# A change to a kernel

A Trainium2 kernel in raw Bass. Each change is traced through the code before it is run; then its result is given, and at the end why.

## The inputs

The reference program's inputs, by name, type and shape:

~~~text
x: float32 [6250, 128]
src: int32 [106250]
dst: int32 [106250]
edge_attr_64: float32 [106250, 64]
L0_gnn_W1: float32 [3, 128, 256]
L0_gnn_b1: float32 [3, 256]
L0_gnn_gamma: float32 [3, 256]
L0_gnn_beta: float32 [3, 256]
L0_gnn_W2: float32 [3, 256, 128]
L0_gnn_b2: float32 [3, 128]
L1_gnn_nw0: float32 [64, 128]
L1_gnn_ew0: float32 [64, 64]
L1_gnn_fnw0: float32 [128, 128]
L1_gnn_fnb0: float32 [128]
L1_gnn_few0: float32 [128, 128]
L1_gnn_feb0: float32 [128]
L1_gnn_g0: float32 [128]
L1_gnn_b0: float32 [128]
L1_gnn_nw1: float32 [64, 128]
L1_gnn_ew1: float32 [64, 128]
L1_gnn_fnw1: float32 [128, 128]
L1_gnn_fnb1: float32 [128]
L1_gnn_few1: float32 [128, 128]
L1_gnn_feb1: float32 [128]
L1_gnn_g1: float32 [128]
L1_gnn_b1: float32 [128]
L1_gnn_nw2: float32 [64, 128]
L1_gnn_ew2: float32 [64, 128]
L1_gnn_fnw2: float32 [128, 128]
L1_gnn_fnb2: float32 [128]
L1_gnn_few2: float32 [128, 128]
L1_gnn_feb2: float32 [128]
L1_gnn_g2: float32 [128]
L1_gnn_b2: float32 [128]
~~~

## The kernel

This version passes the check below. Parts that the changes do not touch are left out, as marked.

~~~python
from contextlib import ExitStack
import concourse.bass as bass
from concourse import mybir
F32, I32, BF16 = mybir.dt.float32, mybir.dt.int32, mybir.dt.bfloat16
ALU = mybir.AluOpType
ACT = mybir.ActivationFunctionType
AX = mybir.AxisListType.X
N, E, D, DE, HID, HALF = 6250, 106250, 128, 64, 256, 64
ROW = D + HALF
L = 3
P = 128
TILE = 125
SPLIT = TILE // 16 * 16
CH = 250
NCH = N // CH
J = 4
GE = P * J
NG = -(-E // GE)
LAST = E - (NG - 1) * GE
W = P // 3
NP = N + W
GT = NG // 2
RING = 8
# ... lines 24 to 29 stand in the diff
        self.base, self.off = base, off
    def __sub__(self, lag):
        return At(self.base, self.off - lag)
    def inside(self, n):
        return self.base is not None or 0 <= self.off < n
    def times(self, m, c=0):
        return self.off * m + c if self.base is None else self.base * m + (self.off * m + c)
def pipeline(e, n, unroll, peel, tail, body):
    end = peel + (n - peel - 1) // unroll * unroll
    for i in range(peel):
        body(At(None, i))
    with e.Fori(peel, end, unroll) as base:
        base = e.bass.s_assert_within(base, peel, end - unroll,
                                      skip_runtime_bounds_check_because="the loop counts by its step")
        for u in range(unroll):
            body(At(base, u))
    for i in range(end, n + tail):
        body(At(None, i))
def wait(e, sem, i, m=1, c=None):
    v = i.times(m, m if c is None else c)
    if not isinstance(v, int) or v > 0:
        e.wait_ge(sem, v)
def gnn_kernel(nc, a, out):
    with ExitStack() as ctx:
        def sb(name, shape, dt=F32):
            return ctx.enter_context(nc.sbuf_tensor(name, shape, dt))
# ... lines 56 to 67 left out
        acc = sb("acc", [P, 2, NP])
        hid = acc
# ... lines 70 to 80 left out
        onehot = sb("onehot", [P, RING, J, P])
# ... lines 82 to 90 left out
        shifts = sb("shifts", [1, NG], I32)
# ... lines 92 to 95 left out
        row_i, row_f = ([slot[0:GT, 2 * t + h, 0:GE] for h in range(2)] for t in (1, 2))
        relw = [slot[0:GT, 6, h * GE // 2:(h + 1) * GE // 2].bitcast(BF16) for h in range(2)]
        ident = sb("ident", [P, P])
        iota_w = sb("iota_w", [P, W])
# ... lines 100 to 106 stand in the diff
        sh = sb("sh", [P, 2 * NCH])
        cmax = sb("cmax", [P, NCH])
        small = sb("small", [P, 16])
        row = sb("row", [1, 2, NG])
        xmax = sb("xmax", [P, 2 * NCH])
        negc = sb("negc", [P, 1])
        flag = sb("flag", [1, 1], I32)
        params = sb("params", [P, 7 + 2 * HID])
        b1, gam, bet, b2 = params[:, 0:2], params[:, 2:4], params[:, 4:6], params[:, 6:7]
        W1 = params[:, 7:7 + HID]
        W2 = params[:, 7 + HID:7 + 2 * HID].rearrange("p (h m) -> p h m", h=2)
        vecs = sb("vecs", [P, 4 * L])
        ps = [ctx.enter_context(nc.psum_tensor(f"ps{i}", [P, 512], F32)) for i in range(8)]
        def cols(i):
            return bass.ds(i.times(CH), CH) if not isinstance(i.times(CH), int) else slice(i.off * CH, (i.off + 1) * CH)
# ... lines 122 to 128 left out
        def pair(k, width=CH):
# ... lines 130 to 143 left out
        def setup_pool(e, S):
            e.memset(ident[:, :], 1.0).then_inc(S("const"), 1)
            e.wait_ge(S("const"), 1)
            e.affine_select(out=ident[:, :], in_=ident[:, :], compare_op=ALU.is_equal, fill=0.0, base=0,
                            pattern=[[-1, P]], channel_multiplier=1).then_inc(S("const"), 1)
            e.iota(iota_w[:, :], pattern=[[1, W]], base=0, channel_multiplier=0,
                   allow_small_or_imprecise_dtypes=True).then_inc(S("const"), 1)
# ... lines 151 to 156 stand in the diff
            e.wait_ge(S("zeros"), 3)
        def setup_dve(e, S):
            def then(ins):
                ins.then_inc(S("v"), 1)
# ... lines 161 to 167 stand in the diff
            then(e.tensor_tensor(iota_p[:, :], iota_t[:, 0:1], iota_t[:, 3:4], ALU.add))
            e.wait_ge(S("indices"), 16 * 4)
            for h in range(2):
                e.tensor_copy(row_f[h], row_i[h].bitcast(I32)).then_inc(S("row_f"), 1)
            e.tensor_copy(rel[:, :, :], dst_i).then_inc(S("rel"), 1)
            then(e.tensor_copy(start_f, start_i))
            e.wait_ge(S("row_f"), 2)
            for h in range(2):
                then(e.tensor_copy(small[0:GT, h:h + 1], row_f[h][:, 0:1]))
                e.tensor_scalar(relw[h], row_f[h], small[0:GT, h:h + 1], None, ALU.subtract).then_inc(S("relw"), 1)
            e.wait_ge(S("rel"), 1)
            then(e.tensor_tensor(rel[:, :, :], rel[:, :, :],
                                 start_f.rearrange("p (g o) -> p g o", o=1).broadcast_to([P, NG, J]), ALU.subtract))
            flat = rel[:, :, :].rearrange("p g j -> p (g j)")
            then(e.tensor_reduce(small[:, 2:3], flat, AX, ALU.max))
            then(e.tensor_reduce(small[:, 3:4], flat, AX, ALU.min))
            then(e.tensor_scalar(small[:, 3:4], small[:, 3:4], -float(W), None, ALU.mult))
            then(e.tensor_reduce(small[:, 8:9], small[:, 2:4], AX, ALU.max))
            e.sem_inc(S("worst"), 1)
            e.wait_ge(S("starts"), 16)
# ... lines 188 to 197 stand in the diff
                g = vecs[:, 4 * l + 2:4 * l + 3]
                then(e.tensor_scalar(g, g, (1.0 + EPS) ** -0.5, None, ALU.mult))
        def shift_pe(e, S):
            e.wait_ge(S("max_col"), 1)
            e.transpose(ps[2][0:1, 0:P], small[:, 11:12], ident[:, :]).then_inc(S("max_row"), 1)
            e.wait_ge(S("max_one"), 1)
            e.matmul(ps[3][:, 0:1], ones[:, :], small[0:1, 12:13], start=True, stop=True).then_inc(S("max_all"), 1)
        def shift_dve(e, S):
            e.tensor_reduce(small[:, 11:12], cmax[:, :], AX, ALU.max).then_inc(S("max_col"), 1)
            shift_rest(e, S)
        def shift_rest(e, S):
            e.wait_ge(S("max_row"), 1)
            e.tensor_reduce(small[0:1, 12:13], ps[2][0:1, 0:P], AX, ALU.max).then_inc(S("max_one"), 1)
            e.wait_ge(S("max_all"), 1)
            e.tensor_scalar(negc[:, :], ps[3][:, 0:1], -1.0, None, ALU.mult).then_inc(S("shift"), 1)
            e.tensor_scalar(small[0:1, 10:11], small[0:1, 12:13], RANGE, small[0:1, 10:11], ALU.is_gt, ALU.max).then_inc(S("shift"), 1)
            e.wait_ge(S("shift"), 2)
            e.tensor_copy(flag[0:1, 0:1], small[0:1, 10:11]).then_inc(S("shift"), 1)
        SHIFT = "max_col max_row max_one max_all shift".split()
        def row_stats(e, S, rows, i, t=None):
# ... lines 218 to 224 left out
            def then(ins):
                v[0] += 1
                ins.then_inc(S("scale"), 1)
                e.wait_ge(S("scale"), v[0])
# ... lines 229 to 259 left out
        def setup_phase():
            TILES = 2 * NCH
            PART = TILES // 5
# ... lines 263 to 290 left out
            def dve(e, S):
                for k in range(5):
                    at = slice(k * PART, (k + 1) * PART)
                    e.wait_ge(S(f"x{k}"), 32)
# ... lines 295 to 302 stand in the diff
                e.tensor_tensor(xmax[0:TILE, :], xmax[0:TILE, :], sc[0:TILE, :], ALU.mult).then_inc(S("xmax"), 1)
                e.wait_ge(S("xmax"), 6)
                e.tensor_tensor(xmax[0:TILE, :], xmax[0:TILE, :], sh[0:TILE, :], ALU.add).then_inc(S("xmax"), 1)
                e.wait_ge(S("xmax"), 7)
# ... lines 307 to 312 stand in the diff
                    e.wait_ge(S("turn"), i + 1)
                    e.tensor_copy(in_order(xT[:, i * STEP * TILE:i * STEP * TILE + n]), by_node(ps[4 + i % 4][:, 0:n])).then_inc(S("xT"), 1)
            def act(e, S):
                for k in range(5):
                    at = slice(k * PART, (k + 1) * PART)
                    by_sixteens(e, x_rows[:, at, :], a["x"][:, k * PART * D:(k + 1) * PART * D].rearrange("p (t d) -> p t d", d=D), S(f"x{k}"))
                row_roots(e, S)
                for i in range(STEPS):
                    if i >= 4:
                        e.wait_ge(S("turn"), i - 3)
                        e.wait_ge(S(TABLE[i % 4]), 32 * (i // 4))
                    for k, t in enumerate(tiles(i)):
                        ins = e.activation(hrow[i % 4][:, k, :], x_rows[:, t, :], ACT.Relu, bias=sh[0:TILE, t:t + 1],
# ... lines 326 to 336 stand in the diff
                    for k in range(len(tiles(i))):
                        ins = e.transpose(ps[4 + i % 4][:, k * TILE:(k + 1) * TILE], hrow[i % 4][:, k, :], ident[0:TILE, 0:TILE])
                    ins.then_inc(S("turn"), 1)
            names = ("zeros indices starts src weights vecs row_f rel relw rel_out const worst worst_row v x0 x1 x2 x3 x4 xmax "
                     "stats var root scale norm h turn xT").split() + TABLE + SHIFT
# ... lines 342 to 344 left out
        def node_general(who, e, S):
            if who == "dve":
                def step(i):
                    q = acc[:, 0, cols(i)]
                    e.reciprocal(q, acc[:, 0, cols(i)]).then_inc(S("quot"), 1)
                    wait(e, S("quot"), i, 3, 1)
                    e.tensor_tensor(q, q, acc[:, 1, cols(i)], ALU.mult).then_inc(S("quot"), 1)
                    wait(e, S("quot"), i, 3, 2)
                    e.tensor_tensor(q, q, xT[:, cols(i)], ALU.add).then_inc(S("quot"), 1)
# ... lines 354 to 358 left out
        def relay(sweeps):
            def part(who, e, S):
                before = 1
                if who == "dve":
                    e.sem_inc(S("baton"), 1)
                for turns in sweeps:
                    def lap(g):
                        for k, (owner, step) in enumerate(turns):
                            if owner == who:
                                e.wait_ge(S("baton"), g.times(len(turns), k + before))
                                begin(e, S)
                                step(e, S, g)
                                begin(e, S)
                                e.drain()
                                e.sem_inc(S("baton"), 1)
                    with e.Fori(0, NG - 1, 1) as base:
                        lap(At(base, 0))
                    lap(At(None, NG - 1))
                    before += len(turns) * NG
                e.wait_ge(S("baton"), before)
                e.drain()
# ... lines 380 to 382 left out
        def bias(l, k):
# ... lines 384 to 392 left out
        def all_gather(name, jobs):
            def step(e, S, g):
# ... lines 395 to 400 left out
                e.wait_ge(S("gather_all_" + name), g.times(m, m))
# ... lines 402 to 404 left out
        def take_destinations(name):
            def step(e, S, g):
                e.dma_start(drow[:, :], a["dst_pad"][one(g), :]).then_inc(S(name), 16)
                e.wait_ge(S(name), g.times(16, 16))
            return step
        def turn_rows(bank, rows, width=P):
# ... lines 411 to 414 left out
        def few0_of(e, bank, t, e0T):
            to = bank[:, :].rearrange("p (h t a q) -> p t h a q", h=2, t=2, a=2)[:, t, :, :, :]
            return e.matmul(to, few0_e[t][:, :], e0T.rearrange("p (h a) q -> p h a q", a=2), start=True, stop=True)
        def edges_general(attr, term):
            m, ex_m, exps = work[:, 0, :], work[:, 1:3, :], work[:, 1, :]
            eaT = work[:, 3, 0:2 * P]
            e0T = work[0:HALF, 5, :]
            er = ring[:, 1, :, 2 * D:2 * D + HALF]
            term_out = spare[:, 0, :]
# ... lines 424 to 437 left out
            def load_attr(e, S, g):
                e.dma_start(eaT, a["edge_attr"][one(g), :, :].rearrange("o p q -> (o p) q")).then_inc(S("all_ea"), 16)
                e.wait_ge(S("all_ea"), g.times(16, 16))
# ... lines 441 to 449 left out
            def few_e0(e, S, g):
# ... lines 451 to 454 left out
            def store_term(e, S, g):
                e.dma_start(e0_few[one(g), :, :].rearrange("o p q -> (o p) q"), term_out).then_inc(S("all_term"), 16)
                e.wait_ge(S("all_term"), g.times(16, 16))
# ... lines 458 to 475 left out
            def part(who, e, S):
                if who == "dve":
                    e.memset(greatest, 0.0)
                    e.memset(acc[:, 0, :], TINY)
                    e.memset(acc[:, 1, :], 0.0)
                    e.drain()
                passes(who, e, S)
                node_general(who, e, S)
            return part
        def edge_layers_general():
            X, A, T = work[:, 0, :], work[:, 1, :], work[:, 2, :]
            own, other = ring[:, 0, :, :], ring[:, 1, :, 0:ROW]
            dst_f = small[:, 0:J]
            def load_dst(e, S, g):
                e.dma_start(dst_cols[:, 0:J].rearrange("p (o j) -> p o j", o=1),
                            a["dst_pad"][one(g), :].rearrange("o (p j) -> p o j", j=J)).then_inc(S("all_cols"), 16)
                e.wait_ge(S("all_cols"), g.times(16, 16))
# ... lines 493 to 498 left out
            def load_term(e, S, g):
                e.dma_start(X, e0_few[one(g), :, :].rearrange("o p q -> (o p) q")).then_inc(S("all_term"), 16)
                e.wait_ge(S("all_term"), g.times(16, 16))
# ... lines 502 to 539 left out
        def gathers(e, S, i, table, dst, tag):
            s = i.off % RING
            wait(e, S("idx"), i)
# ... lines 543 to 549 left out
        def first_indices(e, S):
            for g in range(RING):
                e.activation(idx_ring[:, g, :], src_idx[:, g, :], ACT.Copy).then_inc(S("idx"), 1)
        def next_indices(e, S, i):
            if i.base is not None or i.off + RING < NG:
                e.activation(idx_ring[:, i.off % RING, :].rearrange("p (o j) -> p o j", o=1),
                             src_idx[:, bass.ds(i.times(1, RING), 1), :], ACT.Copy).then_inc(S("idx"), 1)
        def make_onehot(e, i, onehot=onehot):
            g = bass.ds(i.times(1), 1)
            to = rel[:, g, :].rearrange("p o j -> p (o j)").rearrange("p (j o) -> p j o", o=1).broadcast_to([P, J, W])
            at = iota_w[:, :].rearrange("p (o w) -> p o w", o=1).broadcast_to([P, J, W])
            return e.tensor_tensor(onehot[:, i.off % RING, :, 0:W], to, at, ALU.is_equal)
        def window_start(e, i):
            return e.value_load(starts[0:1, bass.ds(i.times(1), 1)], min_val=0, max_val=N - 1)
# ... lines 564 to 575 stand in the diff
            def attributes_used(e, S, k):
                if attr:
                    wait(e, S("e0"), k)
                else:
                    wait(e, S("sums"), k)
            def sync(e, S):
                e.dma_start(params[:, :], a["params"][layer, :, :]).then_inc(S("params"), 16)
                if both:
                    def step(i):
                        if i.inside(NG):
                            attributes_used(e, S, i - 4)
                            begin(e, S)
                            at = slice(i.off, i.off + 1) if i.base is None else bass.ds(i.times(1), 1)
                            e.dma_start(eaT[i.off % 4], a["edge_attr"][at, :, :].rearrange("o p q -> (o p) q")
                                        ).then_inc(S(f"ea{i.off % 4}"), 16)
                        if term and (i - 6).inside(NG):
                            k = i - 6
                            wait(e, S("term"), k)
                            begin(e, S)
                            dst = e0_few[bass.ds(k.times(1), 1), :, :].rearrange("o p q -> (o p) q")
                            e.dma_start(dst, term_out[k.off % 4]).then_inc(S(f"term_out{k.off % 4}"), 16)
                    pipeline(e, NG, RING, RING, 6, step)
                    if term:
                        for s in range(4):
                            e.wait_ge(S(f"term_out{s}"), 16 * (NG // 4))
                e.wait_ge(S("params"), 16)
            def pool(e, S):
                def step(i):
                    summed(e, S, i - RING)
                    gathers(e, S, i, msg_table, msg, layer)
                pipeline(e, NG, RING, RING, 0, step)
            def act(e, S):
                first_indices(e, S)
                e.activation(acc[:, 0, 0:N], xT, ACT.Copy).then_inc(S("kept"), 1)
                def step(i):
                    if i.inside(NG):
                        gathered(e, S, i, layer)
# ... lines 613 to 624 stand in the diff
                    if attr:
                        for h in range(J // 2):
                            ins = e.matmul(bank[:, c0 + h * P:c0 + (h + 1) * P], eaT[k.off % 4][:, h * P:(h + 1) * P],
                                           ew0_pair[:, :], start=True, stop=True)
                        return ins
                    return e.matmul(bank[:, c0:c0 + 2 * P], ew0_pair[:, :], eaT[k.off % 4], start=True, stop=True)
                def node_sums(k, bank):
                    s = k.off % RING
                    wait(e, S("mexp"), k)
                    wait(e, S("onehot"), k)
                    for n, rows in enumerate((ex, msg)):
                        for j in range(J):
                            ins = e.matmul(bank[:, n * P:(n + 1) * P], rows[:, s, j, :], onehot[:, s, j, :],
                                           start=(j == 0), stop=(j == J - 1))
                    return ins
                def step(i):
                    if not both and i.inside(NG):
# ... lines 642 to 651 stand in the diff
                        node_sums(k, bank)
                        wait(e, S("er"), k)
                        for j in range(J):
                            ins = e.matmul(bank[0:HALF, 2 * P:3 * P], er[k.off % RING][:, j, :], onehot[:, k.off % RING, j, :],
                                           start=(j == 0), stop=(j == J - 1))
                        ins.then_inc(S("sums"), 1)
# ... lines 658 to 666 stand in the diff
                        wait(e, S("e0T"), i - banks)
                        wait(e, S("acc"), i - lead - banks)
                        if i.inside(NG):
                            ins = attributes(i, bank, 2 * P)
# ... lines 671 to 677 stand in the diff
                    e.memset(t[:, 1, :], 0.0).then_inc(S("zero"), 1)
                e.wait_ge(S("zero"), 8)
                def onehot_of(i):
                    summed(e, S, i - RING)
                    make_onehot(e, i).then_inc(S("onehot"), 1)
# ... lines 683 to 689 stand in the diff
                        onehot_of(i)
                        if attr:
                            e0_by_edge(i)
                    if i.inside(NG):
                        s = i.off % RING
                        wait(e, S("exp"), i)
                        e.scalar_tensor_tensor(out=msg[:, s, :, :], in0=msg[:, s, :, :], scalar=EPS_MSG,
                                               in1=ex[:, s, :, :], op0=ALU.add, op1=ALU.mult).then_inc(S("mexp"), 1)
                    if (i - late).inside(NG):
# ... lines 699 to 701 left out
                        wait(e, S("acc"), k - 1)
                        new = ps[(k.off + lead) % banks][:, 0:2 * P].rearrange("p (k w) -> p k w", k=2)[:, :, 0:W]
                        e.tensor_tensor(sums[k.off % 4][:, :, 0:W], sums[(k.off - 1) % 4][:, :, bass.ds(by, W)], new,
                                        ALU.add).then_inc(S("acc"), 1)
                        if attr:
# ... lines 707 to 709 left out
                            e.tensor_tensor(place, place, ps[k.off % banks][0:HALF, 2 * P:2 * P + W], ALU.add).then_inc(S("agg0"), 1)
                    if term and i.inside(NG):
                        wait(e, S("sums"), i)
                        wait(e, S("few_e0"), i - RING)
                        e.tensor_scalar(er[i.off % RING], ps[i.off % banks][:, 2 * P:4 * P].rearrange("p (j c) -> p j c", j=J), 0.0,
                                        None, ALU.max).then_inc(S("e0T"), 1)
# ... lines 716 to 719 left out
                    if (i - late).inside(NG):
                        k = i - late
                        wait(e, S("acc"), k)
                        e.reciprocal(aggr[k.off % 4], sums[k.off % 4][:, 0, 0:W]).then_inc(S("over"), 1)
                    if (i - late - 1).inside(NG):
# ... lines 725 to 727 left out
                        wait(e, S("acc"), k)
                        e.tensor_tensor(t, t, sums[k.off % 4][:, 1, 0:W], ALU.mult).then_inc(S("quot"), 1)
                    if (i - late - 2).inside(NG):
                        k = i - late - 2
                        w = window_start(e, k)
                        if k.base is None and k.off == 0:
                            e.wait_ge(S("kept"), 1)
                        wait(e, S("quot"), k)
# ... lines 736 to 744 stand in the diff
                e.wait_ge(S("params"), 16)
            general = general_part(edges_general(attr, term))
# ... lines 747 to 753 stand in the diff
            def pool(e, S):
                if last:
                    return
                def step(i):
                    wait(e, S("x_new"), i)
                    begin(e, S)
# ... lines 760 to 782 stand in the diff
                e.wait_ge(S("root"), 1)
                then(e.reciprocal(sc[:, 0:2], sc[:, 0:2]))
                then(e.tensor_tensor(sc[:, 0:2], sc[:, 0:2], gam[:, :], ALU.mult))
                then(e.tensor_tensor(sh[:, 0:2], mean, sc[:, 0:2], ALU.mult))
                then(e.tensor_tensor(sh[:, 0:2], bet[:, :], sh[:, 0:2], ALU.subtract))
                e.sem_inc(S("norm"), 1)
                def out_rows(i):
                    if i.inside(NCH):
# ... lines 791 to 796 left out
                        e.tensor_scalar(b, ps[i.off % 4][:, 0:CH], b2[:, :], 0.0, ALU.add, ALU.max).then_inc(S("x_new"), 1)
# ... lines 798 to 803 left out
                    if last and (i - 2).inside(NCH):
                        k = i - 2
                        at = slice(2 * k.off, 2 * k.off + 2) if k.base is None else bass.ds(k.times(2), 2)
# ... lines 807 to 814 left out
                    if not last and (i - 1).inside(NCH):
                        k = i - 1
                        wait(e, S("x_new"), k)
                        c = slice(k.off, k.off + 1) if k.base is None else bass.ds(k.times(1), 1)
                        e.tensor_reduce(cmax[:, c], xc[k.off % 4], AX, ALU.max).then_inc(S("cmax"), 1)
                if last:
                    e.wait_ge(S("x_in"), 32)
                pipeline(e, NCH, 4, 8, 3 if last else 2, out_rows)
                if not last:
# ... lines 824 to 836 stand in the diff
                def out_rows(i):
                    if i.inside(NCH):
                        wait(e, S("W2"), i - 4)
                        for h in range(2):
                            ins = e.activation(hr[i.off % 4][:, h, :], hid[:, h, cols(i)], ACT.Relu,
                                               bias=sh[:, h:h + 1], scale=sc[:, h:h + 1])
# ... lines 843 to 855 stand in the diff
                        wait(e, S("x_new"), i - 4)
                        for h in range(2):
                            ins = e.matmul(ps[i.off % 4][:, 0:CH], W2[:, h, :], hr[i.off % 4][:, h, :],
# ... lines 859 to 871 left out
            def sync(e, S):
# ... lines 873 to 886 left out
                    by_sixteens(e, rows_of(msg_table, i), hrow[i.off % 4], S(TABLE[i.off % 4]))
                pipeline(e, NCH, 4, 4, 0, step)
                stores(e, S, TABLE, NCH)
# ... lines 890 to 896 stand in the diff
            nrow = [ring[0:TILE, 4 + b, 2, 0:2 * D].rearrange("p (k d) -> p k d", k=2) for b in range(4)]
            hrow = [ring[0:TILE, 4 + b, 0:2, 0:ROW] for b in range(4)]
            xc = [work[:, 0, b * 256:b * 256 + CH] for b in range(2)]
            x1 = [work[:, 1 + b // 2, b % 2 * 256:b % 2 * 256 + CH] for b in range(4)]
            parts = [slot[0:TILE, b, 0:3 * ROW].bitcast(BF16).rearrange("p (k q d) -> p k q d", k=2, q=3) for b in range(4)]
            rest = [spare[0:TILE, b, 0:2 * ROW].rearrange("p (k d) -> p k d", k=2) for b in range(2)]
            zero = spare[0:W, 2, 0:3 * ROW // 2].bitcast(BF16)
            def pe(e, S):
                def step(i):
# ... lines 906 to 913 left out
                    if (i - 2).inside(NCH):
# ... lines 915 to 917 left out
                        e.matmul(ps[2 + k.off % 2][:, 0:CH], lin["nw0"][:, :], xc[k.off % 2], start=True, stop=True).then_inc(S("nw0"), 1)
                    if (i - 3).inside(NCH):
# ... lines 920 to 922 left out
                        e.matmul(ps[4][:, 0:CH], lin["fnw0"][:, :], Z0[:, cols(k)], start=True, stop=True).then_inc(S("fnw0"), 1)
                    if (i - 5).inside(NCH):
# ... lines 925 to 927 left out
                        e.matmul(ps[5][:, 0:CH], nw1_pair[:, :], x1[k.off % 4], start=True, stop=True).then_inc(S("nw1"), 1)
# ... lines 929 to 938 left out
            def act(e, S):
                row_roots(e, S)
                def step(i):
# ... lines 942 to 944 left out
                    if (i - 2).inside(NCH):
                        k = i - 2
                        wait(e, S("nw0"), k)
                        e.activation(Z0[HALF:P, cols(k)], ps[2 + k.off % 2][HALF:P, 0:CH], ACT.Relu).then_inc(S("h0"), 1)
                    if (i - 3).inside(NCH):
# ... lines 950 to 952 left out
                        e.activation(x1[k.off % 4], ps[4][:, 0:CH], ACT.Relu, bias=bias(0, 0)).then_inc(S("y"), 1)
                    if (i - 5).inside(NCH):
                        k = i - 5
                        wait(e, S("nw1"), k)
                        e.activation(Z1[HALF:P, cols(k)], ps[5][HALF:P, 0:CH], ACT.Relu).then_inc(S("h1"), 1)
                pipeline(e, NCH, 4, 8, 5, step)
            def dve(e, S):
                e.memset(zero, 0.0).then_inc(S("zero"), 1)
                row_scales(e, S)
                def step(i):
                    if (i - 1).inside(NCH):
# ... lines 964 to 966 left out
                        e.tensor_copy(in_order(xc[k.off % 2]), by_node(ps[k.off % 2][:, 0:CH])).then_inc(S("xc"), 1)
                    if (i - 4).inside(NCH):
                        k = i - 4
                        wait(e, S("y"), k)
                        e.tensor_scalar(x1[k.off % 4], x1[k.off % 4], bias(0, 2), bias(0, 3), ALU.mult, ALU.add).then_inc(S("x1"), 1)
                    if (i - 6).inside(NCH):
# ... lines 973 to 985 left out
                        e.tensor_tensor(rest[b % 2], hrow[b], parts[b][:, :, 0, :], ALU.subtract).then_inc(S("high"), 1)
                pipeline(e, NCH, 4, 12, 6, step)
            def pool(e, S):
                def step(i):
                    b = i.off % 4
                    begin(e, S)
                    e.memset(Z1[0:HALF, cols(i)], 0.0).then_inc(S("z"), 1)
                    e.memset(Z2[:, cols(i)], 0.0).then_inc(S("z"), 1)
# ... lines 994 to 999 left out
                    e.tensor_tensor(parts[b][:, :, 2, :], rest[b % 2], parts[b][:, :, 1, :], ALU.subtract).then_inc(S("low"), 1)
                for i in range(NCH):
                    step(At(None, i))
                e.memset(Z1[0:HALF, N:NP], 0.0).then_inc(S("z"), 1)
                e.memset(Z2[:, N:NP], 0.0).then_inc(S("z"), 1)
                e.wait_ge(S("z"), 2 * NCH + 2)
            def sync(e, S):
                e.wait_ge(S("zero"), 1)
                e.dma_start(h_parts[N:NP, :, :].rearrange("r k d -> r (k d)"), zero).then_inc(S("zeros"), 16)
# ... lines 1009 to 1026 left out
        def edge_layers_phase():
# ... lines 1028 to 1030 left out
            left = xT_all[:, RING * GE:(RING + 1) * GE].rearrange("p (j c) -> p j c", j=J)
# ... lines 1032 to 1035 left out
            def sync(e, S):
                def step(i):
                    if i.inside(NG):
# ... lines 1039 to 1043 left out
                        at = bass.ds(i.times(1), 1)
# ... lines 1045 to 1047 left out
                        for q in range(3):
                            e.dma_start(window[q * W:(q + 1) * W, s, :], h_parts[bass.ds(w, W), q, :]).then_inc(S(f"window{s}"), 16)
                        e.dma_start(X1[s], e0_few[at, :, :].rearrange("o p q -> (o p) q")).then_inc(S(f"term{s}"), 16)
# ... lines 1051 to 1063 left out
            def pe(e, S):
                def step(i):
# ... lines 1066 to 1080 left out
                    if (i - 2).inside(NG):
# ... lines 1082 to 1084 left out
                        turn(e, S, k, ps[3 + k.off % 2], D, HALF, D).then_inc(S("turn2"), 1)
# ... lines 1086 to 1098 left out
                    if (i - 7).inside(NG):
# ... lines 1100 to 1103 left out
                        wait(e, S("onehot"), k)
# ... lines 1105 to 1110 left out
            def act(e, S):
                first_indices(e, S)
                def by_edge(k, bank, c0, name):
                    return e.activation(ring[:, k.off % RING, :, c0:c0 + HALF],
                                        bank[:, :].rearrange("p (j c) -> p j c", j=J)[:, :, 0:HALF], ACT.Relu).then_inc(S(name), 1)
                def step(i):
                    if i.inside(NG):
# ... lines 1118 to 1121 left out
                        e.activation(A[i.off % 2], X1[i.off % RING], ACT.Relu, bias=bias(0, 1)).then_inc(S("A"), 1)
# ... lines 1123 to 1125 left out
                    if (i - 6).inside(NG):
                        k = i - 6
                        wait(e, S("left"), k)
                        e.activation(parts[k.off % 2][1], left, ACT.Copy).then_inc(S("mid"), 1)
                    if (i - 5).inside(NG):
# ... lines 1131 to 1133 left out
                        e.activation(parts[k.off % 2][0], ring[:, k.off % RING, :, ROW:ROW + D], ACT.Copy).then_inc(S("high"), 1)
                    if (i - 3).inside(NG):
# ... lines 1136 to 1138 left out
                        e.activation(C[k.off % 2], ps[5][:, :], ACT.Relu, bias=bias(1, 1)).then_inc(S("C"), 1)
# ... lines 1140 to 1143 left out
            def dve(e, S):
# ... lines 1145 to 1149 left out
                def step(i):
# ... lines 1151 to 1154 left out
                    if i.inside(NG):
                        s = i.off % RING
                        wait(e, S("turn1"), i)
                        wait(e, S(f"term{s}"), i, 2, 16 - 2 * s)
# ... lines 1159 to 1164 left out
                    if (i - 8).inside(NG):
# ... lines 1166 to 1169 left out
                        for half, Z in ((slice(0, HALF), Z1), (slice(HALF, P), Z2)):
                            place = Z[half, bass.ds(w, W)]
                            e.tensor_tensor(place, place, ps[7][half, 0:W], ALU.add).then_inc(S("agg"), 1)
                    if (i - 4).inside(NG):
                        k = i - 4
                        wait(e, S("sums"), k - RING)
                        make_onehot(e, k, onehot_b).then_inc(S("onehot"), 1)
                    if (i - 6).inside(NG):
                        k = i - 6
                        wait(e, S("mid"), k)
                        e.tensor_tensor(parts[k.off % 2][2], left, parts[k.off % 2][1], ALU.subtract).then_inc(S("low"), 1)
                    if (i - 5).inside(NG):
# ... lines 1182 to 1184 left out
                        e.tensor_tensor(left, ring[:, k.off % RING, :, ROW:ROW + D], parts[k.off % 2][0],
                                        ALU.subtract).then_inc(S("left"), 1)
# ... lines 1187 to 1192 left out
        def output_phase():
# ... lines 1194 to 1198 left out
            def pe(e, S):
                def step(i):
                    if i.inside(NCH):
                        wait(e, S("y"), i - 2)
                        e.matmul(ps[i.off % 2][:, 0:CH], lin["fnw1"][:, :], Z1[:, cols(i)], start=True, stop=True).then_inc(S("fnw1"), 1)
                    if (i - 1).inside(NCH):
# ... lines 1205 to 1207 left out
                        e.matmul(ps[2 + k.off % 2][0:HALF, 0:CH], lin["nw2"][:, 0:HALF], y[k.off % 2], start=True, stop=True).then_inc(S("nw2"), 1)
# ... lines 1209 to 1272 left out
        for made in ((hidden_phase(),) * 2, edge_layers_phase(), (output_phase(),) * 2):
# ... lines 1274 to 1280 left out
            def S(name):
                if name.startswith("gather"):
                    if name not in gather_sems:
                        gather_sems[name] = sem(name)
                    return gather_sems[name]
                return shared[turn][used.index(name)]
            return S
        block = ctx.enter_context(nc.Block())
        def program(e, who):
# ... lines 1290 to 1297 left out
            def run(list_of_phases):
                for name, used, parts in list_of_phases:
                    if who == "sync" and done:
                        last, turn = done[-1]
# ... lines 1302 to 1329 left out
def laid_out(x, np):
# ... lines 1331 to 1353 left out
    return dict(
# ... lines 1355 to 1360 left out
        params=np.concatenate([halves(x["L0_gnn_b1"]), halves(x["L0_gnn_gamma"]), halves(x["L0_gnn_beta"]),
# ... lines 1362 to 1377 left out
~~~

## The check

Each version is built for the chip and then run in the instruction-level simulator with its race detector on. The run must end, and the outputs must be finite and agree with the reference within bounds. A version can fail by a data race, a semaphore race, a deadlock, NaN or inf, wrong values, a read of memory that it has not written, or a refusal by the build. The simulator fills memory that was never written with NaN and refuses most reads of bytes that still belong to an earlier tile. The race detector takes semaphore waits and drains, with what follows from them, as order. Queue order serves between TensorE's matmuls and transposes, except in the row-tile case below; on another engine it does not order a compute instruction's write after an earlier compute instruction's read, whatever the distance. It also counts as data races, when nothing orders them, two engines on one PSUM bank and 32-partition quadrant, reads included; two matmuls from different row tiles of one tiling mode into one bank and quadrant; and two Pool instructions in which different Q7 cores both read or both write the same 16 partitions, the cores being counted from each operand's start partition. A wait on an engine's compute instruction covers its earlier compute instructions. Most reads of SBUF or PSUM bytes last written under another tensor's name are refused, padding included.

## Change 1, to the kernel above

~~~diff
--- before.py
+++ after.py
@@ -24,6 +24,11 @@
 EPS_MSG, EPS = 1e-7, 1e-5
 TINY = 1e-37
 RANGE = 60.0
+HC = 31 * RING
+BEHIND = 3 * RING
+DONE = RING + 9
+NHC = (NG - BEHIND) // RING
+REST = (N - NHC * HC) // 3
 MATS = ["nw0", "few1", "fnw0", "fnw1", "fnw2", "nw2", "nw1", "ew0", "ew1", "ew2", "few0_e0", "few0_e1", "few0_h"]
 class At:
     def __init__(self, base, off):
@@ -100,7 +105,9 @@
         iota_p = sb("iota_p", [P, 1])
         iota_t = sb("iota_t", [P, 4])
         ones = sb("ones", [1, P])
-        stat = sb("stat", [P, 2, NCH, 6])
+        stat = sb("stat", [P, 2, (NHC + 3) * RING])
+        stat6 = sb("stat6", [P, 2, NHC + 3, 6])
+        ends = sb("ends", [1, NHC])
         mv = sb("mv", [P, 3, 2 * NCH])
         rstat = slot[0:TILE, 7, 0:2 * NCH * 6].rearrange("p (t s) -> p t s", s=6)
         sc = sb("sc", [P, 2 * NCH])
@@ -151,6 +158,8 @@
             e.iota(iota_t[:, 0:1], pattern=[[0, 1]], base=0, channel_multiplier=1,
                    allow_small_or_imprecise_dtypes=True).then_inc(S("const"), 1)
             e.memset(ones[:, :], 1.0).then_inc(S("const"), 1)
+            e.iota(ends[:, :], pattern=[[HC, NHC]], base=HC, channel_multiplier=0,
+                   allow_small_or_imprecise_dtypes=True).then_inc(S("const"), 1)
             e.memset(xT_all[:, N:NP], 0.0).then_inc(S("zeros"), 1)
             e.memset(Z0[:, :], 0.0).then_inc(S("zeros"), 1)
             e.memset(onehot[:, :, :, :], 0.0).then_inc(S("zeros"), 1)
@@ -161,7 +170,7 @@
                 then.n += 1
                 e.wait_ge(S("v"), then.n)
             then.n = 0
-            e.wait_ge(S("const"), 5)
+            e.wait_ge(S("const"), 6)
             then(e.tensor_scalar(iota_t[:, 1:2], iota_t[:, 0:1], float(W), -float(W), ALU.is_ge, ALU.mult))
             then(e.tensor_scalar(iota_t[:, 2:3], iota_t[:, 0:1], 2.0 * W, -float(W), ALU.is_ge, ALU.mult))
             then(e.tensor_tensor(iota_t[:, 3:4], iota_t[:, 1:2], iota_t[:, 2:3], ALU.add))
@@ -188,10 +197,16 @@
             then(e.tensor_copy(row[:, 0, :], starts[:, :]))
             then(e.memset(row[:, 1, :], 0.0))
             then(e.tensor_tensor(row[:, 1, 1:NG], row[:, 0, 1:NG], row[:, 0, 0:NG - 1], ALU.subtract))
+            then(e.tensor_reduce(small[0:1, 13:14], row[:, 1, :], AX, ALU.min))
+            then(e.tensor_scalar(small[0:1, 13:14], small[0:1, 13:14], -float(W), None, ALU.mult))
+            then(e.tensor_tensor(ends[:, :], ends[:, :], row[:, 0, DONE + 1:DONE + 1 + NHC * RING:RING], ALU.subtract))
+            then(e.tensor_reduce(small[0:1, 14:15], ends[:, :], AX, ALU.max))
+            then(e.tensor_scalar(small[0:1, 14:15], small[0:1, 14:15], float(W), None, ALU.mult))
             then(e.tensor_scalar(row[:, 1, :], row[:, 1, :], float(W), 0.0, ALU.min, ALU.max))
             then(e.tensor_copy(shifts[:, :], row[:, 1, :]))
             e.wait_ge(S("worst_row"), 1)
-            then(e.tensor_reduce(small[0:1, 9:10], ps[0][0:1, 0:P], AX, ALU.max))
+            then(e.tensor_reduce(small[0:1, 15:16], ps[0][0:1, 0:P], AX, ALU.max))
+            then(e.tensor_reduce(small[0:1, 9:10], small[0:1, 13:16], AX, ALU.max))
             then(e.tensor_scalar(small[0:1, 10:11], small[0:1, 9:10], float(W), None, ALU.is_ge))
             e.wait_ge(S("vecs"), 16)
             for l in range(L):
@@ -295,8 +310,6 @@
                     e.tensor_reduce(xmax[0:TILE, at], x_rows[:, at, :], AX, ALU.max).then_inc(S("xmax"), 1)
                     for t in range(k * PART, (k + 1) * PART):
                         e.bn_stats(rstat[:, t, :], x_rows[:, t, :]).then_inc(S("stats"), 1)
-                    if k == 0:
-                        setup_dve(e, S)
                 e.wait_ge(S("stats"), TILES)
                 row_scales(e, S)
                 e.wait_ge(S("xmax"), 5)
@@ -307,6 +320,7 @@
                 e.memset(small[:, 11:12], 0.0).then_inc(S("xmax"), 1)
                 e.wait_ge(S("xmax"), 8)
                 e.tensor_reduce(small[0:TILE, 11:12], xmax[0:TILE, :], AX, ALU.max).then_inc(S("max_col"), 1)
+                setup_dve(e, S)
                 shift_rest(e, S)
                 for i in range(STEPS):
                     n = len(tiles(i)) * TILE
@@ -326,11 +340,12 @@
                                            scale=sc[0:TILE, t:t + 1])
                     ins.then_inc(S("h"), 1)
             def pe(e, S):
-                e.wait_ge(S("const"), 5)
-                e.wait_ge(S("worst"), 1)
-                e.transpose(ps[0][0:1, 0:P], small[:, 8:9], ident[:, :]).then_inc(S("worst_row"), 1)
-                shift_pe(e, S)
+                e.wait_ge(S("const"), 6)
                 for i in range(STEPS):
+                    if i == 4:
+                        e.wait_ge(S("worst"), 1)
+                        e.transpose(ps[0][0:1, 0:P], small[:, 8:9], ident[:, :]).then_inc(S("worst_row"), 1)
+                        shift_pe(e, S)
                     e.wait_ge(S("h"), i + 1)
                     if i >= 4:
                         e.wait_ge(S("xT"), i - 3)
@@ -564,12 +579,17 @@
         def edges_phase(layer):
             attr, term = layer == 0, layer == 1
             both = attr or term
-            lead, banks, late = (0, 4, 3) if attr else (3, 4, 3) if term else (0, 8, 7)
+            lead, banks, late = 3 if term else 0, 4, 3
             eaT = [work[:, s, 0:2 * P] for s in range(4)]
             er = [ring[:, s, :, 2 * D:2 * D + HALF] for s in range(RING)]
             term_out = [spare[:, b, :] for b in range(4)]
             sums = [work[:, s, 256:256 + 4 * W].rearrange("p (k w) -> p k w", k=2) for s in range(4)]
             aggr = [work[:, s, 256 + 4 * W:256 + 5 * W] for s in range(4)]
+            def chunk(t, at=0):
+                t = t - at
+                return t - BEHIND if t.off % RING == 0 and (t.base is not None or 0 <= t.off - BEHIND < NHC * RING) else None
+            def part(c):
+                return slice(c.times(31), c.times(31) + HC) if c.base is None else bass.ds(c.times(31), HC)
             def summed(e, S, k):
                 if k.base is not None or k.off >= 0:
                     wait(e, S("sums"), k, 1, 1 + lead)
@@ -613,12 +633,18 @@
                         e.activation(ex[:, i.off % RING, :, :], msg[:, i.off % RING, :, :], ACT.Exp,
                                      bias=negc[:, :]).then_inc(S("exp"), 1)
                         next_indices(e, S, i)
-                    if term and (i - 4).inside(NG):
-                        k = i - 4
+                    if term and (i - 2).inside(NG):
+                        k = i - 2
                         wait(e, S("few_e0"), k)
                         wait(e, S(f"term_out{k.off % 4}"), k, 4, -4 * (k.off % 4))
-                        e.activation(term_out[k.off % 4], ps[4 + k.off % 4][:, :], ACT.Copy).then_inc(S("term"), 1)
-                pipeline(e, NG, RING, RING, 4, step)
+                        e.activation(term_out[k.off % 4], ps[4 + k.off % 2][:, :], ACT.Copy).then_inc(S("term"), 1)
+                    c = chunk(i, 4)
+                    if c is not None:
+                        wait(e, S("W1"), c, 1, RING)
+                        for h in range(2):
+                            ins = e.activation(hid[:, h, part(c)], ps[6][:, h * 256:h * 256 + HC], ACT.Identity, bias=b1[:, h:h + 1])
+                        ins.then_inc(S("hid"), RING)
+                pipeline(e, NG, RING, 4 * RING, 4, step)
             def pe(e, S):
                 def attributes(k, bank, c0):
                     wait(e, S(f"ea{k.off % 4}"), k, 4, 16 - 4 * (k.off % 4))
@@ -642,10 +668,10 @@
                         wait(e, S("acc"), i - banks)
                         node_sums(i, ps[i.off % banks]).then_inc(S("sums"), 1)
                     if attr and i.inside(NG):
-                        wait(e, S("er"), i - 4)
-                        attributes(i, ps[4 + i.off % 4], 0).then_inc(S("e0"), 1)
-                    if attr and (i - 4).inside(NG):
-                        k = i - 4
+                        wait(e, S("er"), i - 2)
+                        attributes(i, ps[4 + i.off % 2], 0).then_inc(S("e0"), 1)
+                    if attr and (i - 2).inside(NG):
+                        k = i - 2
                         bank = ps[k.off % banks]
                         wait(e, S("acc"), k - banks)
                         wait(e, S("agg0"), k - banks)
@@ -658,9 +684,9 @@
                     if term and (i - lead - 1).inside(NG):
                         k = i - lead - 1
                         wait(e, S("e0T"), k)
-                        wait(e, S("term"), k - 4)
+                        wait(e, S("term"), k - 2)
                         for t in range(2):
-                            ins = few0_of(e, ps[4 + k.off % 4], t, er[k.off % RING])
+                            ins = few0_of(e, ps[4 + k.off % 2], t, er[k.off % RING])
                         ins.then_inc(S("few_e0"), 1)
                     if term and (i.inside(NG) or (i - lead).inside(NG)):
                         bank = ps[i.off % banks]
@@ -671,7 +697,17 @@
                         if (i - lead).inside(NG):
                             ins = node_sums(i - lead, bank)
                         ins.then_inc(S("sums"), 1)
-                pipeline(e, NG, RING, 2 * RING, 4, step)
+                    c = chunk(i, 2 if attr else lead)
+                    if c is not None:
+                        if c.base is None and c.off == 0:
+                            e.wait_ge(S("params"), 16)
+                        wait(e, S("node"), c, 1, DONE + 1)
+                        wait(e, S("hid"), c)
+                        for h in range(2):
+                            ins = e.matmul(ps[6][:, h * 256:h * 256 + HC], W1[:, h * P:(h + 1) * P], acc[:, 0, part(c)],
+                                           start=True, stop=True)
+                        ins.then_inc(S("W1"), RING)
+                pipeline(e, NG, RING, 4 * RING, 4, step)
             def dve(e, S):
                 for t in sums:
                     e.memset(t[:, 0, :], TINY).then_inc(S("zero"), 1)
@@ -683,7 +719,7 @@
                 def e0_by_edge(k):
                     wait(e, S("e0"), k)
                     summed(e, S, k - RING)
-                    e.tensor_scalar(er[k.off % RING], ps[4 + k.off % 4][:, 0:J * HALF].rearrange("p (j c) -> p j c", j=J), 0.0, None,
+                    e.tensor_scalar(er[k.off % RING], ps[4 + k.off % 2][:, 0:J * HALF].rearrange("p (j c) -> p j c", j=J), 0.0, None,
                                     ALU.max).then_inc(S("er"), 1)
                 def step(i):
                     if i.base is None and i.off == 0:
@@ -736,9 +772,17 @@
                         wait(e, S("node"), k - 1)
                         e.tensor_tensor(acc[:, 0, bass.ds(w, W)], aggr[k.off % 4], xT_all[:, bass.ds(w, W)],
                                         ALU.add).then_inc(S("node"), 1)
-                pipeline(e, NG, RING, 2 * RING, late + 2, step)
+                    c = chunk(i, 7)
+                    if c is not None:
+                        wait(e, S("hid"), c, 1, RING)
+                        for h in range(2):
+                            st = stat[:, h, slice(c.off, c.off + 6) if c.base is None else bass.ds(c.times(1), 6)]
+                            ins = e.bn_stats(st, hid[:, h, part(c)])
+                        ins.then_inc(S("stats"), RING)
+                pipeline(e, NG, RING, 4 * RING, late + 2, step)
+                e.wait_ge(S("stats"), NHC * RING)
             names = ["params", "kept", "over", "quot", "node", "issued", "er", "exp", "e0", "agg0", "mexp", "acc", "sums", "zero",
-                     "onehot", "idx"] + ["e0T", "few_e0", "term"] + [f"{n}{s}" for n in ("ea", "term_out") for s in range(4)]
+                     "onehot", "idx", "W1", "hid", "stats"] + ["e0T", "few_e0", "term"] + [f"{n}{s}" for n in ("ea", "term_out") for s in range(4)]
             def general_sync(e, S):
                 e.dma_start(params[:, :], a["params"][layer, :, :]).then_inc(S("params"), 16)
                 edges_general(attr, term)("sync", e, S)
@@ -747,7 +791,10 @@
             general["sync"] = general_sync
             return (("edges", names, dict(sync=sync, pool=pool, act=act, pe=pe, dve=dve)),
                     ("general edges", ["issued", "params", "quot"] + ALL, general))
-        def nodes_phase(last):
+        def nodes_phase(last, whole):
+            left = [(NHC * HC + n * REST, REST) for n in range(3)]
+            left = [(c * HC, HC) for c in range(NHC)] + left if whole else left
+            first = 0 if whole else NHC
             hr = [work[:, b, 0:2 * CH].rearrange("p (h n) -> p h n", h=2) for b in range(4)]
             xc = [work[:, 4 + b // 2, b % 2 * 256:b % 2 * 256 + CH] for b in range(4)]
             hrow = [ring[0:TILE, b, 0, 0:2 * D].rearrange("p (k d) -> p k d", k=2) for b in range(4)]
@@ -760,23 +807,20 @@
                     e.tensor_copy(xT[:, cols(i)], xc[i.off % 4]).then_inc(S("x_kept"), 1)
                 pipeline(e, NCH, 4, 4, 0, step)
             def dve(e, S):
-                def stats(k):
-                    wait(e, S("hid"), k)
+                for n, (at, width) in enumerate(left):
+                    e.wait_ge(S("hid"), n + 1)
                     for h in range(2):
-                        if k.base is None:
-                            st = stat[:, h, k.off, :]
-                        else:
-                            st = stat[:, h, bass.ds(k.times(1), 1), :].rearrange("p o s -> p (o s)")
-                        e.bn_stats(st, hid[:, h, cols(k)]).then_inc(S("stats"), 1)
-                pipeline(e, NCH, 5, 5, 0, stats)
-                e.wait_ge(S("stats"), 2 * NCH)
+                        c = (first + n) * RING
+                        e.bn_stats(stat[:, h, c:c + 6], hid[:, h, at:at + width]).then_inc(S("stats"), 1)
+                e.wait_ge(S("stats"), 2 * len(left))
                 v = [0]
                 def then(ins):
                     v[0] += 1
                     ins.then_inc(S("scale"), 1)
                     e.wait_ge(S("scale"), v[0])
+                then(e.tensor_copy(stat6[:, :, :, :], stat[:, :, :].rearrange("p h (c s) -> p h c s", s=RING)[:, :, :, 0:6]))
                 for h in range(2):
-                    then(e.bn_aggr(mv[:, h, 0:2], stat[:, h, :, :].rearrange("p c s -> p (c s)")))
+                    then(e.bn_aggr(mv[:, h, 0:2], stat6[:, h, :, :].rearrange("p c s -> p (c s)")))
                 mean, var = (mv[:, 0:2, k] for k in range(2))
                 then(e.tensor_scalar(sc[:, 0:2], var, EPS, None, ALU.add))
                 e.sem_inc(S("var"), 1)
@@ -824,13 +868,12 @@
                     e.wait_ge(S("cmax"), NCH)
                     shift_dve(e, S)
             def act(e, S):
-                def hidden(i):
-                    wait(e, S("W1"), i)
+                for n, (at, width) in enumerate(left):
+                    e.wait_ge(S("W1"), n + 1)
                     for h in range(2):
-                        ins = e.activation(hid[:, h, cols(i)], ps[i.off % 5][:, h * 256:h * 256 + CH], ACT.Identity,
+                        ins = e.activation(hid[:, h, at:at + width], ps[n % 5][:, h * 256:h * 256 + width], ACT.Identity,
                                            bias=b1[:, h:h + 1])
                     ins.then_inc(S("hid"), 1)
-                pipeline(e, NCH, 5, 5, 0, hidden)
                 e.wait_ge(S("var"), 1)
                 e.activation(sc[:, 0:2], sc[:, 0:2], ACT.Sqrt).then_inc(S("root"), 1)
                 e.wait_ge(S("norm"), 1)
@@ -843,13 +886,13 @@
                         ins.then_inc(S("hr"), 1)
                 pipeline(e, NCH, 4, 4, 0, out_rows)
             def pe(e, S):
-                def hidden(i):
-                    wait(e, S("hid"), i - 5)
+                for n, (at, width) in enumerate(left):
+                    if n >= 5:
+                        e.wait_ge(S("hid"), n - 4)
                     for h in range(2):
-                        ins = e.matmul(ps[i.off % 5][:, h * 256:h * 256 + CH], W1[:, h * P:(h + 1) * P], acc[:, 0, cols(i)],
+                        ins = e.matmul(ps[n % 5][:, h * 256:h * 256 + width], W1[:, h * P:(h + 1) * P], acc[:, 0, at:at + width],
                                        start=True, stop=True)
                     ins.then_inc(S("W1"), 1)
-                pipeline(e, NCH, 5, 5, 0, hidden)
                 def out_rows(i):
                     if i.inside(NCH):
                         wait(e, S("hr"), i)
@@ -890,7 +933,7 @@
             names = "W1 hid issued mid_out x_in row_stats x_new x_kept stats scale var root norm W2 turn cmax hr rows".split() + TABLE + SHIFT
             return ("nodes", names, dict(sync=sync, pool=pool, act=act, pe=pe, dve=dve))
         for layer in range(L):
-            for made in (edges_phase(layer), (nodes_phase(layer == L - 1),) * 2):
+            for made in (edges_phase(layer), [nodes_phase(layer == L - 1, whole) for whole in (False, True)]):
                 phases.append(made[0])
                 general_phases.append(made[1])
         def hidden_phase():
~~~

### Trace

1. Hunks in order.
- Constants: HC=248, BEHIND=24, DONE=17, NG=208, NHC=(208-24)//8=23, REST=(6250-5704)/3=182.
- Buffers: `stat` becomes [P,2,208]; `stat6` [P,2,26,6] and `ends` [1,23] are new.
- setup_pool: an iota into `ends`, a sixth `const` increment. setup_dve: waits for 6 and writes small columns 13, 14, 15, 9.
- Setup DVE runs setup_dve after `max_col`; PE runs the worst/shift work at i==4.
- edges_phase: lead/banks/late, helpers `chunk` and `part`, banks 4+k%2 in place of 4+k%4, bank 6 for the hidden product, semaphores W1, hid, stats stepping by 8, peel 32.
- nodes_phase: `left` list, stats copy to `stat6`, two variants.

2. Setup constants. Pool increments `const` for memset, affine_select, iota_w, iota_t, ones, ends: six. DVE and PE wait for 6. `ends` holds 248(c+1), 23 values, matching `pattern=[[HC, NHC]], base=HC`. The slice `DONE + 1:DONE + 1 + NHC * RING:RING` is 18:202:8, which gives 18..194, 23 values. Shapes agree. `small[0:1, 13:16]` reads columns 13, 14, 15; each is written on partition 0 under `small` and each write goes through `then`. It closes.

3. Does the new guard cover what the fast path assumes? Column 14 is positive if 248(c+1) exceeds the start of group 18+8c, and it is multiplied by W, so the `is_ge W` test fires for any integer excess. Column 13 fires for any negative step of the starts, taken before the clamp. So where the guard does not fire, groups from 18+8c on write only columns at or beyond 248(c+1).

4. Can the moved setup_dve deadlock? DVE: row_scales, max_col, setup_dve (waits `worst_row`), shift_rest. PE does steps 0..3 first, needing h 1..4. ACT steps 0..3 wait for no turn or table; they need `sh`, which DVE finished before setup_dve. PE then reaches i==4, waits `worst` (incremented in setup_dve before its worst_row wait), transposes into ps[0], then does shift_pe. DVE answers max_row with max_one in shift_rest. PE next wants xT≥1, which DVE produces after shift_rest. Fifty tiles at no more than four per 2 KiB bank give at least 13 steps, so i==4 exists. No cycle.

5. Does the move open a race? ACT now writes `hrow` and reads `x_rows` while DVE works on slot 2..6, rel and small. x_rows was already being loaded beside setup_dve before. The setup `hrow` and the homes of dst_i and start_i are in lines left out, so that overlap cannot be decided here. In `small`, columns 11 and 12 are disjoint from 0..3, 8..10 and 13..15.

6. Chunk indices. The pipeline runs 0..31 peeled, base 32..192 by 8, then from 200. ACT (at=4): i=28 gives c=0; in the loop u=4 gives c=base-24, 8..168; i=204 gives 176. ACT's last trip is 211, so c=184 is never reached. PE at 0, 2 or 3 has first trip 24, 26 or 27 and last 200, 202 or 203. DVE (at=7): i=31, u=7, then i=207. Every engine does 23 chunks. `part(176)` is columns 5456..5704, inside N. stat offset 176..182 is inside 208.

7. Is the PE read ordered? It waits `node` ≥ c+18, so groups 0..c+17 (c counted in groups) have finished, and DVE's first node write waited for `kept`, so ACT's copy is covered. The `params` wait stands before the first chunk. ACT waits W1 ≥ c+8, then writes both halves of acc over the columns PE has read; this also carries the b1 order. PE waits `hid` ≥ c before reusing ps[6], and with v=0 the first wait is rightly skipped. DVE waits hid ≥ c+8 before bn_stats. Later node writes are disjoint by step 3. acc[:,1] has no other use in the fast edge phase's printed lines. ps[6] holds 0:248 and 256:504, within one 512-word bank, and is touched by no other matmul there, since layer 0's attributes and few_e0 use banks 4 and 5 and the other matmuls banks 0 to 3. Both halves use start; per the Trainium skill's PSUM page that clears bits and not data, and nothing accumulates.

8. Banks with %2. Attr: PE waits er(i-2) before writing 4+i%2, which is the reader of that bank. Term: PE waits term(k-2), also its reader. Layer 2, four banks: PE waits acc(i-4), and acc reads ps[k%4]. late=3 shifts acc, over, quot and node together, in the relative order that the other layers have.

9. Can the term layer deadlock? ACT step i waits few_e0(i-2), which PE does in step i+2. PE needs e0T(i-2), term(i-4), and for the preceding step i+1 mexp(i-2), acc(i-6). All but term(i-4), which ACT raises in its own step i-2, come from DVE steps ≤ i-2, which need exp ≤ i-2, already issued. few_e0 stands before the sums of step i+2. term_out waits for the DMA of k-4, issued in sync step k+2, needing sums(k-2), PE step k-2. Fine.

10. Chunk waits. Layer 2, PE step i needs groups ≤ i-7, done in DVE step i-2. Attr needs ≤ i-9, DVE step i-4. Term needs ≤ i-10, DVE step i-5. None needs a sum that PE has not issued. DVE step i waits on ACT step i-3, whose few_e0(i-5) is PE step i-1, needing DVE steps ≤ i-4. No cycle.

11. Increment by 8 on compute instructions: the skill's overview says compute semaphores step by 1, yet the printed waits only need the totals: 8 per chunk, 184 at the end. A builder refusal cannot be read from these lines.

12. Nodes phase. Fast: pieces 5704, 5886, 6068, ending at 6250; stat offsets 184, 192, 200. Whole: 26 pieces, PE waits hid n-4 from n=5 for banks n%5. Stats waits are 6 and 52, two per piece. The copy takes the first six of each eight words, all written, so bn_aggr meets no NaN. Piece widths 248 and 182 differ; correctness needs aggregation weighted by the counts in each record, on which the Trainium skill does not say anything. Both widths are even and below 512.

13. Space grows by 464+1248+92 bytes, about 1.8 KiB, and the total cannot be formed. The riskiest new access is ACT's in-place write of `hid` over acc behind DVE's moving windows. It closes through `wait(e, S("node"), c, 1, DONE + 1)`, the W1 wait and the `ends` guard. The remaining doubts are unseen: hrow's home, the increment of 8 and unequal counts. The forecast is that the version passes.

Verdict before the run: it passes the check (chance of passing: 77 in 100).

### Result

The version deadlocked.

~~~text
DeadlockException: Deadlock detected!
simulate(): machine quiescent with 21 timeline(s) still parked — deadlock:
  core 0 I-10664: parked on SemWait { wait: SyncWait { sync_type: semaphore, id: 159, ant_name: Some("phase1_sem17"), wait_mode: sem_ge_imm, wait_value: Some(1), wait_reg: None }, receive_overhead_ns: 29 }
  core 0 I-18720: parked on SemWait { wait: SyncWait { sync_type: semaphore, id: 150, ant_name: Some("phase1_sem8"), wait_mode: sem_ge_imm, wait_value: Some(28), wait_reg: None }, receive_overhead_ns: 11 }
  core 0 I-245: parked on SemWait { wait: SyncWait { sync_type: semaphore, id: 150, ant_name: Some("phase1_sem8"), wait_mode: sem_ge_reg, wait_value: None, wait_reg: Some("SP_tmp_219") }, receive_overhead_ns: 0 }
  core 0 I-3753: parked on SemWait { wait: SyncWait { sync_type: semaphore, id: 154, ant_name: Some("phase1_sem12"), wait_mode: sem_ge_reg, wait_value: None, wait_reg: Some("Pool_tmp_3749") }, receive_overhead_ns: 8 }
  core 0 I-6611: parked on SemWait { wait: SyncWait { sync_type: semaphore, id: 158, ant_name: Some("phase1_sem16"), wait_mode: sem_ge_imm, wait_value: Some(8), wait_reg: None }, receive_overhead_ns: 8 }
[cut]
~~~

## Trying a fix

Counted along the edge phase's names, `phase1_sem17` is `hid`, 16 is `W1` and 8 is `e0`. PE (I-10664) waits for `hid` 1, ACT (I-6611) for `W1` 8, DVE (I-18720) for `e0` 28; the rest is cut. `wait(e, S("hid"), c)` leaves its last argument None, so it takes m, here 1, and asks for c + 1. For c = 0 PE waits at trip 26 for ACT's first `hid`, while ACT waits for the `W1` that follows it. PE has issued 27 `e0`, so DVE stops too. Step 7's v=0 is wrong. The repair must ask for exactly c, the total after the previous chunk: a constant of 0. The same slip stops every later chunk at c + 1; the other new chunk waits pass their constants.

~~~diff
--- before.py
+++ after.py
@@ -703,5 +703,5 @@
                             e.wait_ge(S("params"), 16)
                         wait(e, S("node"), c, 1, DONE + 1)
-                        wait(e, S("hid"), c)
+                        wait(e, S("hid"), c, 1, 0)
                         for h in range(2):
                             ins = e.matmul(ps[6][:, h * 256:h * 256 + HC], W1[:, h * P:(h + 1) * P], acc[:, 0, part(c)],
~~~

At c = 0 the wait is skipped, and at c = 8 to 176 it asks for what ACT's earlier chunks have added, so `ps[6]` is still protected against overwriting and the cycle is gone. The one line serves all three layers and adds no space. The deadlock may have hidden a fault in later phases: merging records of widths 248 and 182, or a race over left-out aliases. These weigh moderately; a pass is likelier. Chance of passing: 81 in 100.

The patched version passed the check.

The run confirms that the threshold was the fault: with it mended, the check passes; the patched version was not run on a chip. Not all the rest of the message is cut: it also prints the SP queue parked on `e0` (I-245) and Pool on semaphore 12, `sums` (I-3753), both of which PE raises. The patch cures the deadlock and adds no order beyond what reusing `ps[6]` needs. It takes back no part of the change. The faults that the forecast feared in later phases did not show in this check, and the printed code shows no second place to mend.

## Why change 1 failed

The deciding rule is the arithmetic of the printed helper, `v = i.times(m, m if c is None else c)`: a default wait counts the trip it is given as done. Before the change that suited these lines. The hidden product stood in the nodes phase, where PE waited with `wait(e, S("hid"), i - 5)`, so the lag in the index named an earlier trip, and the activations there needed no later matmul. The new line dropped the lag but kept the default. A chip would hang too: the Trainium skill's page on debugging hangs lists unsatisfiable semaphore waits as a cause.

The trace in hindsight. Step 7 went wrong at "PE waits `hid` ≥ c" and "with v=0 the first wait is rightly skipped". The evident intent of the line was taken for its value, although the same step counted the threshold of the neighbouring `wait(e, S("W1"), c, 1, RING)` correctly as c+8.

Step 10's "No cycle" checked `node`, sums and `few_e0` but did not put PE's `hid` wait beside ACT's `W1` wait, so its conclusion is false. The waits that step 9 lists hold, but it leaves out the same pair, so its "Fine" does not clear the term layer, which has the same line. Step 13 repeats the W1 wait as a closing line without asking whether it can be reached. The doubts of step 11 (increments of 8) and step 12 (unequal piece widths) are both present in the patched version, so neither fails this check.

To carry over. When a new producer and consumer pair shares a buffer through a wait helper with a default offset, evaluate both thresholds numerically at the first and second trips. The buffer-reuse wait must cover the last use of the buffer, and must ask for no increment that itself depends on work standing behind this wait.
